# A change to a kernel

A Trainium2 kernel in raw Bass. Each change is traced through the code before it is run; then its result is given, and at the end why.

## The inputs

The reference program's inputs, by name, type and shape:

~~~text
L0_attn_hidden_states: float32 [4, 256, 256]
L0_attn_position_ids: int32 [4, 256]
L0_attn_q_w: float32 [256, 256]
L0_attn_k_w: float32 [256, 256]
L0_attn_v_w: float32 [256, 256]
L0_attn_o_w: float32 [256, 256]
L0_attn_W1: float32 [32, 8, 8]
L0_attn_b1: float32 [32, 1, 8]
L0_attn_ttt_norm_weight: float32 [32, 8]
L0_attn_ttt_norm_bias: float32 [32, 8]
L0_attn_ttt_lr_weight: float32 [32, 1, 256]
L0_attn_ttt_lr_bias: float32 [32, 1]
L0_attn_learnable_token_idx: float32 [16]
L0_attn_post_norm_weight: float32 [256]
L0_attn_post_norm_bias: float32 [256]
L0_ffn_router_gate: float32 [8, 256]
L0_ffn_expert_gate_up: float32 [8, 256, 256]
L0_ffn_expert_down: float32 [8, 128, 256]
~~~

## The kernel

This version passes the check below. Parts that the changes do not touch are left out, as marked.

~~~python
import concourse.bass as bass
from concourse import mybir
from contextlib import ExitStack
F32 = mybir.dt.float32
U32 = mybir.dt.uint32
ALU = mybir.AluOpType
ACT = mybir.ActivationFunctionType
AX = mybir.AxisListType
P = 128
B, L, HS = 4, 256, 256
NH, HD, K = 32, 8, 16
NG = 8
GT = L // NG
KC = HS // P
HH = P // HD
C1 = HD + 1
NE, NI = 8, 128
NF = 2 * B
NS = NF * NE // 2
FIRST_HALF = [0, 3, 2, 3, 3, 3, 4, 4]
SLOTS = [0, 3, 4, 4, 4, 4, 5, 5]
SMALL_WIDTHS = dict(gam=HD, bet=HD, w0=C1 * HD, lrb=1, gam_row=HS, bet_row=HS, lti=K, inv=K, iota=NE, bmask=4,
                    cmask=4, mask_tok=GT, mask_last=GT, post_w=KC, post_b=KC, ident=P, sel=P)
SMALL, SMALL_N = {}, 0
# ... lines 25 to 27 left out
EPS, EPS_IN = 1e-6, 1e-5
F32R = mybir.dt.float32r
TOP = 0xFFFFF000
BR = P + 1
def build(nc, x_bt_d, x_tok_d, small_d, wkv_d, wq_d, wlr_d, wrt_d, gup_d, down_d, wo_d, out_d):
    wblk_d = nc.dram_tensor("w_blocks", [B * KC * BR, P], F32, kind="Internal")
    with ExitStack() as ctx:
        def sb(name, shape, dt=F32):
            return ctx.enter_context(nc.sbuf_tensor(name, shape, dt))
        def sem(name):
            return ctx.enter_context(nc.semaphore(name))
        bank = [ctx.enter_context(nc.psum_tensor(f"bank{i}", [P, 512], F32)) for i in range(8)]
# ... lines 40 to 50 left out
        def part(name):
            a, n = SMALL[name]
            return small[:, a:a + n]
        ident, bmask, cmask, mask_tok, mask_last, iota, inv, lti = (
            part(k) for k in ("ident", "bmask", "cmask", "mask_tok", "mask_last", "iota", "inv", "lti"))
# ... lines 56 to 81 left out
        xqT = sb("xqT", [P, KC, B, L])
        xqm = sb("xqm", [P, 2, KC, B, 4, GT])
        KP = sb("KP", [P, 2, C1, GT])
        QP = sb("QP", [P, 2, HD, GT])
        eta = sb("eta", [P, NG * GT])
        sig = sb("sig", [P, NG * GT])
        W = sb("W", [P, 2, C1 * HD])
        wmean = sb("wmean", [P, C1])
        pr1 = sb("pr1", [P, HD * K * C1])
        pr2 = sb("pr2", [P, C1 * HD * K])
        T = sb("T", [P, 5, HD * K])
        S = sb("S", [P, 3, K])
# ... lines 94 to 99 left out
        hb = sb("hb", [P, 5, HD * K])
        sgb = sb("sgb", [P, HD, GT])
        sgT = sb("sgT", [P, HS])
        sgpad = sb("sgpad", [P, 2, NH, B, HD])
        dW = sb("dW", [P, C1 * HD])
        A = sb("A", [P, 2, 4, KC * B * GT])
# ... lines 106 to 115 left out
        hh = sb("hh", [P, 2, 2, NI])
        hT = sb("hT", [P, 2, 2, P])
        G = sb("G", [P, NF, HS])
        pe_warm = sb("pe_warm", [P, 256])
        warm = sb("warm", [P, 2 * NG])
        xqb = sb("xqb", [P, 2, B, HS])
        zc = x_bt[:, :, :].rearrange("p (u b) c -> p u (b c)", u=2)
        yn = xn[:, :, :].rearrange("p (u b) c -> p u b c", u=2)
        biasr = xn[0:4, :, :].rearrange("p (u b) c -> p u (b c)", u=2)
# ... lines 125 to 133 left out
        osd = sb("osd", [P, B])
        ors = sb("ors", [P, B])
        yT = sb("yT", [P, 2, KC, P])
        def flat(a):
            return a.rearrange("p a b c -> p (a b c)") if len(a.shape) == 4 else a.rearrange("p a b -> p (a b)")
        sgpad_flat = sgpad[:, :, :, :, :].rearrange("p r h b d -> p (r h b d)")
        gup = (sgpad_flat, flat(G[:, :, :]))
        xnL = sgpad_flat.rearrange("p (k b t) -> p k b t", k=KC, b=B)
        top = flat(x_bt[:, :, :])
        splits = [(gup[0], flat(gup_hi[:, 0]), flat(gup_lo[:, 0])), (gup[1], flat(gup_hi[:, 1]), flat(gup_lo[:, 1])),
                  (sgpad_flat, flat(xnL_hi[:, :, :, :]), flat(xnL_lo[:, :, :, :]))]
        names = """warm x_a x_b small wkv wq wlr wrt gup0 gup1 down wo xt
            dve0 pool0 var std xn xnT xnTc kch kchc qch qchc eta etaT sig wt
            pair0 pair0T rows rowsc xqb route gap s12 wx rdve
            zero_w zero_d top hi split queries pair pair_done sc scored mask masked chain vrc rstd sg w w_saved w_loaded b_saved
            sgT sgp z0 z zc gu gact h hTp hT y g
            zg zv zs post0 ov os yn yTp yT o res fin out"""
        S_ = {n: sem("s_" + n) for n in names.split()}
        ROWS = slice(0, P)
        block = ctx.enter_context(nc.Block())
        def f_bank(f):
            return 2 + f % 4
        @block.sync
        def _(sp):
            sp.dma_start(x_bt[:, 0:4, :], x_bt_d[:, 0:4, :]).then_inc(S_["x_a"], 16)
            sp.dma_start(x_bt[:, 4:8, :], x_bt_d[:, 4:8, :]).then_inc(S_["x_b"], 16)
            sp.dma_start(wq[:, :, :], wq_d).then_inc(S_["wq"], 16)
            sp.dma_start(wrt[:, :, :], wrt_d).then_inc(S_["wrt"], 16)
            for k in range(KC):
                sp.dma_start(gup[k], gup_d[:, k]).then_inc(S_[f"gup{k}"], 16)
            sp.wait_ge(S_["zero_w"], 1)
# ... lines 165 to 168 left out
            def save_w(j):
                sp.wait_ge(S_["w"], 2 * j + 1)
                if j:
                    sp.wait_ge(S_["w_loaded"], 16 * j)
                sp.dma_start(bass.AP(wblk_d, 0, [[HD * P + HD, P], [P, HD], [1, HD]]),
                             W[:, 0, 0:HD * HD].rearrange("p (c d) -> p c d", d=HD)).then_inc(S_["w_saved"], 16)
            def load_w(j):
                sp.wait_ge(S_["w_saved"], 16 * (j + 1))
                if j >= 2:
                    sp.wait_ge(S_["z0"], j - 1)
                sp.dma_start(wblk[:, j % 2, :, :],
                             bass.AP(wblk_d, 0, [[P, P], [BR * P, B * KC], [1, P]])).then_inc(S_["w_loaded"], 16)
            def save_b(j):
                if j:
                    sp.wait_ge(S_["b_saved"], 64 * j)
                else:
                    sp.wait_ge(S_["xnT"], 4)
                for b in range(B):
                    sp.dma_start(biasr[j % 4:j % 4 + 1, j // 4, :].rearrange("p (h b d) -> p b h d", b=B, d=HD)[:, b],
                                 W[b * NH:b * NH + NH, 0, HD * HD:]).then_inc(S_["b_saved"], 16)
            save_w(0)
            load_w(0)
            save_b(0)
            for j in range(NG):
                if j + 1 < NG:
                    save_w(j + 1)
                if j + 1 < NG:
                    load_w(j + 1)
                if j + 1 < NG:
                    save_b(j + 1)
                if j == 7:
                    sp.wait_ge(S_["sc"], 4 * NG)
                    sp.dma_start(x_tok[:, :, :], x_tok_d).then_inc(S_["xt"], 16)
            for f in range(0, NF, 2):
# ... lines 203 to 206 left out
        def _(pool):
            mask_bc = mask[:, :].unsqueeze(1).broadcast_to([P, KC * B, GT])
            def mask_scores(j, i):
                pool.wait_ge(S_["scored"], 4 * j + i)
                scores = A[:, j % 2, i - 1, :].rearrange("p (h t) -> p h t", t=GT)
                pool.tensor_tensor(scores, scores, mask_bc, ALU.mult).then_inc(S_["masked"], 1)
            pool.memset(pe_warm[:, :], 0.0).then_inc(S_["warm"], 1)
# ... lines 214 to 216 left out
            def link(ins):
                n[0] += 1
                ins.then_inc(S_["pool0"], 1)
                pool.wait_ge(S_["pool0"], n[0])
            def centre(full, tree, m):
                v = full.rearrange("p (m d) -> p m d", d=HD)
                t4 = tree.rearrange("p (m d) -> p m d", d=4)
                link(pool.tensor_tensor(t4, v[:, :, 0:4], v[:, :, 4:8], ALU.add))
                link(pool.tensor_tensor(t4[:, :, 0:2], t4[:, :, 0:2], t4[:, :, 2:4], ALU.add))
                link(pool.tensor_tensor(t4[:, :, 0:1], t4[:, :, 0:1], t4[:, :, 1:2], ALU.add))
                link(pool.tensor_scalar(t4[:, :, 0:1], t4[:, :, 0:1], -1.0 / HD, 0.0, ALU.mult, ALU.add))
                return pool.tensor_tensor(v, v, t4[:, :, 0:1].broadcast_to([P, m, HD]), ALU.add)
            pool.wait_ge(S_["small"], 16)
            link(pool.tensor_tensor(grow[:, :], gam_row, bet_row, ALU.mult))
            link(centre(grow[:, :], growtree[:, :], NH))
            pool.wait_ge(S_["wkv"], 16)
            link(pool.tensor_tensor(wt[:, :, :], wk, wv, ALU.subtract))
            link(pool.tensor_tensor(wt[:, :, :], wt[:, :, :], gam_row.unsqueeze(1).broadcast_to([P, KC, HS]), ALU.mult))
            centre(wt[:, :, :].rearrange("p a b -> p (a b)"), wtree[:, :], KC * NH).then_inc(S_["wt"], 1)
            pool.memset(wblk[:, 0, :, :], 0.0).then_inc(S_["zero_w"], 1)
            def masked_queries(j):
                pool.wait_ge(S_["qchc"], 2 + 2 * (j // 4))
                if j >= 2:
                    pool.wait_ge(S_["sc"], 4 * (j - 1))
                for h in range(4):
                    pool.tensor_scalar(xqm[:, j % 2, :, :, h, :], xqT[:, :, :, GT * j:GT * j + GT],
                                       cmask[:, h:h + 1], 0.0, ALU.mult, ALU.add).then_inc(S_["queries"], 1)
            def hidden_product(i):
                pool.wait_ge(S_["gact"], 3 * (i + 1))
                if i >= 2:
                    pool.wait_ge(S_["hTp"], i - 1)
                pool.tensor_tensor(hh[:, i % 2, :, :], gate[:, i % 2, :, :], upw[:, i % 2, :, :],
                                   ALU.mult).then_inc(S_["h"], 1)
            def half_scale(u):
                for k in range(2):
                    pool.wait_ge(S_["zc"], 4 * u + 4)
                    if u:
                        pool.wait_ge(S_["yn"], 2 * (k + 1))
                    pool.tensor_tensor(zg[:, k, :].rearrange("p (b c) -> p b c", c=HS),
                                       zc[:, u, 512 * k:512 * k + 512].rearrange("p (b c) -> p b c", c=HS),
                                       gam_row.unsqueeze(1).broadcast_to([P, 2, HS]), ALU.mult).then_inc(S_["zg"], 1)
            def pad_grads(j):
                pool.wait_ge(S_["sgT"], j + 1)
                if j >= 2:
                    pool.wait_ge(S_["z"], 2 * (j - 1))
                for hf in range(KC):
                    heads = slice(HH * hf, HH * hf + HH)
                    pool.tensor_tensor(sgpad[:, j % 2, heads, :, :],
                                       sgT[:, :].rearrange("p (h d) -> p h d", d=HD)[:, heads].unsqueeze(2)
                                       .broadcast_to([P, HH, B, HD]),
                                       bmask.unsqueeze(1).unsqueeze(3).broadcast_to([P, HH, B, HD]),
                                       ALU.mult).then_inc(S_["sgp"], 1)
            def residual(f):
                pool.wait_ge(S_["res"], f + 1)
                pool.tensor_tensor(G[:, f, :], G[:, f, :], x_tok[:, f, :], ALU.add).then_inc(S_["fin"], 1)
            def lower_half(n):
                full, _, lo = splits[n]
                pool.wait_ge(S_["top"], n + 1)
                pool.tensor_tensor(lo.bitcast(F32R), full, top, ALU.subtract).then_inc(S_["split"], 1)
            lower_half(0)
            masked_queries(0)
            masked_queries(1)
            pool.wait_ge(S_["mask"], 1)
            lower_half(1)
            for i in range(1, 4):
                mask_scores(0, i)
            lower_half(2)
            mask_scores(0, 4)
            pool.wait_ge(S_["route"], 1)
            slot = 0
            for j in range(NG):
                if 1 < j + 1 < NG:
                    masked_queries(j + 1)
                if j == 1:
                    pool.wait_ge(S_["rowsc"], 4)
                    for u in range(2):
                        pool.tensor_tensor(xqb[:, u, :, :], xqb[:, u, :, :],
                                           bet_row.unsqueeze(1).broadcast_to([P, B, HS]), ALU.add).then_inc(S_["xqb"], 1)
                if j == 6:
                    half_scale(0)
                if not j:
                    continue
                mask_scores(j, 1)
                hidden_product(slot)
                mask_scores(j, 2)
                pad_grads(j - 1)
                mask_scores(j, 3)
                hidden_product(slot + 1)
                mask_scores(j, 4)
                for i in range(slot + 2, slot + SLOTS[j]):
                    hidden_product(i)
                slot += SLOTS[j]
            pad_grads(NG - 1)
            for i in range(slot, NS):
                hidden_product(i)
                if i == slot:
                    half_scale(1)
            pool.wait_ge(S_["xt"], 16)
            for f in range(NF):
                residual(f)
        @block.scalar
        def _(act):
            act.dma_start(small[:, :], small_d).then_inc(S_["small"], 16)
            act.dma_start(wkv[:, :, :, :], wkv_d).then_inc(S_["wkv"], 16)
            act.dma_start(wlr[:, :, :], wlr_d).then_inc(S_["wlr"], 16)
            def input_std(u):
                act.wait_ge(S_["var"], u + 1)
                if u == 0:
                    act.wait_ge(S_["dve0"], 3)
                act.activation(std_in[:, 4 * u:4 * u + 4], mv[:, 4 * u:4 * u + 4, 1], ACT.Sqrt,
                               bias=eps_in[:, 0:1]).then_inc(S_["std"], 1)
            def xn_out(u):
                for k in range(KC):
                    i = 2 * u + k
                    act.wait_ge(S_["xnT"], i + 1)
                    act.copy(xnT[:, k, 4 * u:4 * u + 4, :].rearrange("p j t -> p (j t)"), bank[4 + i][:, :]).then_inc(S_["xnTc"], 1)
            def keys_out(n, bk, first, end):
                for hf in range(KC):
                    act.wait_ge(S_["kch"], 2 * n + hf + 1)
                    act.copy(xkT[:, hf, first:end, :].rearrange("p j t -> p (j t)"),
                             bank[bk + hf][:, P * (first % 4):P * (first % 4) + P * (end - first)]).then_inc(S_["kchc"], 1)
            def queries_out(u):
                for hf in range(KC):
                    act.wait_ge(S_["qch"], 2 * u + hf + 1)
                    act.copy(xqT[:, hf, :, P * u:P * u + P].rearrange("p b (j t) -> p j b t", t=GT),
                             bank[hf][:, :].rearrange("p (j b t) -> p j b t", j=4, b=B)).then_inc(S_["qchc"], 1)
            def rates(u):
                act.wait_ge(S_["etaT"], u + 1)
                act.activation(sig[:, P * u:P * u + P], eta[:, P * u:P * u + P], ACT.Sigmoid,
                               bias=lrb).then_inc(S_["sig"], 1)
            def query_rows(u):
                for i in range(2 * u, 2 * u + 2):
                    act.wait_ge(S_["rows"], i + 1)
                    act.copy(xqb[:, u, :, P * (i % 2):P * (i % 2) + P],
                             bank[4 + i % 2][:, :].rearrange("p (b c) -> p b c", b=B)).then_inc(S_["rowsc"], 1)
            def high_half(n):
                act.wait_ge(S_["top"], n + 1)
                act.copy(splits[n][1].bitcast(F32R), top).then_inc(S_["hi"], 1)
            def scores_out(j, i):
                act.wait_ge(S_["sc"], 4 * j + i)
                act.activation(A[:, j % 2, i - 1, :], bank[2 + (j + i) % 2][:, 0:256], ACT.Identity,
                               bias=one[:, 0:1]).then_inc(S_["scored"], 1)
            def step_std(n):
                act.wait_ge(S_["vrc"], n + 1)
                act.activation(rr[:, 0, :], rr[:, 1, :], ACT.Sqrt).then_inc(S_["rstd"], 1)
            def expert_slot(i):
                f, e = divmod(i, 4)
                if i < NS:
                    bk = bank[4 + i % 2][:, :].rearrange("p (e g i) -> p e g i", e=2, g=2)
                    act.wait_ge(S_["gu"], i + 1)
                    if i >= 2:
                        act.wait_ge(S_["h"], i - 1)
                    act.activation(gate[:, i % 2, :, :], bk[:, :, 0, :], ACT.Silu).then_inc(S_["gact"], 1)
                    for r in range(2):
                        act.activation(upw[:, i % 2, r, :], bk[:, r, 1, :], ACT.Copy,
                                       scale=wexp[:, f, 2 * e + r:2 * e + r + 1]).then_inc(S_["gact"], 1)
                if 1 <= i <= NS:
                    act.wait_ge(S_["hTp"], i)
                    if i >= 3:
                        act.wait_ge(S_["y"], i - 2)
                    act.copy(hT[:, (i - 1) % 2, :, :].rearrange("p e t -> p (e t)"), bank[6][:, 0:2 * P]).then_inc(S_["hT"], 1)
                if i >= 5 and e == 1:
                    act.wait_ge(S_["y"], i - 1)
                    act.activation(G[:, f - 1, :], bank[7][:, 0:HS], ACT.Silu).then_inc(S_["g"], 1)
            def preload_sqrt(n):
                act.activation(warm[:, n:n + 1], eps[:, :], ACT.Sqrt)
            def half_out(u):
                if u:
                    act.wait_ge(S_["zv"], 2)
                views = (zsq.rearrange("p w (k h d) -> p (w k) h d", k=2, d=HD),
                         x_bt[:, 4 * u:4 * u + 4, :].rearrange("p b (h d) -> p b h d", d=HD))
                for view, func in zip(views, (ACT.Square, ACT.Copy)):
                    for k in range(2):
                        if func == ACT.Square:
                            act.wait_ge(S_["z"], 8 * u + 6 + k + 1)
                        act.activation(view[:, :, HH * k:HH * k + HH, :].rearrange("p b h d -> p h b d"),
                                       bank[k][:, :].rearrange("p (h b d) -> p h b d", b=B, d=HD), func
                                       ).then_inc(S_["zc"], 1)
            def norm_z(u):
                for k in range(2):
                    act.wait_ge(S_["zv"], 2 * u + k + 1)
                    act.activation(zs[:, k, :], zv[:, k, :], ACT.Sqrt, bias=eps[:, 0:1], scale=1.0 / HD).then_inc(S_["zs"], 1)
            def norm_o(u):
                for k in range(2):
                    act.wait_ge(S_["ov"], 2 * u + k + 1)
                    act.activation(osd[:, 2 * k:2 * k + 2], omv[:, 2 * k:2 * k + 2, 1], ACT.Sqrt,
                                   bias=eps[:, 0:1]).then_inc(S_["os"], 1)
            def post_rows(f):
                act.wait_ge(S_["yTp"], f + 1)
                if f >= 2:
                    act.wait_ge(S_["o"], f - 1)
                for k in range(KC):
                    act.activation(yT[:, f % 2, k, :], bank[f_bank(f)][:, P * k:P * k + P], ACT.Identity,
                                   scale=post_w[:, k:k + 1], bias=post_b[:, k:k + 1]).then_inc(S_["yT"], 1)
            input_std(0)
            input_std(1)
            xn_out(0)
            keys_out(0, 2, 0, 1)
            rates(0)
            keys_out(1, 0, 1, 4)
            preload_sqrt(0)
            step_std(0)
            queries_out(0)
            high_half(0)
            xn_out(1)
            keys_out(2, 0, 4, 8)
            scores_out(0, 1)
            scores_out(0, 2)
            step_std(1)
            scores_out(0, 3)
            act.wait_ge(S_["split"], 1)
            for k in range(KC):
                for u in range(2):
                    act.copy(xnL[:, k, :, P * u:P * u + P].rearrange("p b (j t) -> p j b t", t=GT),
                             xnT[:, k, 4 * u:4 * u + 4, :].rearrange("p j (b t) -> p j b t", b=B)).then_inc(S_["xnTc"], 1)
            query_rows(0)
            scores_out(0, 4)
            high_half(1)
            queries_out(1)
            step_std(2)
            high_half(2)
            query_rows(1)
            rates(1)
            act.wait_ge(S_["gap"], 1)
            act.activation(s12[:, 0, :], gap[:, :], ACT.Sigmoid).then_inc(S_["s12"], 1)
            act.activation(s12[:, 1, :], gap[:, :], ACT.Sigmoid, scale=-1.0).then_inc(S_["s12"], 1)
            preload_sqrt(1)
            scores_out(1, 1)
            step_std(3)
            slot = 0
            for j in range(1, NG):
                if j > 2:
                    step_std(2 * j)
                if j == 5:
                    half_out(0)
                scores_out(j, 2)
                if j == 1:
                    act.wait_ge(S_["wx"], 1)
                    expert_slot(0)
                scores_out(j, 3)
                expert_slot(slot + 1)
                scores_out(j, 4)
                for i in range(slot + 2, slot + FIRST_HALF[j]):
                    expert_slot(i)
                if j > 1:
                    preload_sqrt(2 * j)
                    step_std(2 * j + 1)
                for i in range(slot + FIRST_HALF[j], slot + SLOTS[j]):
                    expert_slot(i)
                slot += SLOTS[j]
                if j == 1:
                    preload_sqrt(3)
                    step_std(4)
                if j + 1 < NG:
                    scores_out(j + 1, 1)
                    expert_slot(slot)
                if 1 < j < NG - 1:
                    preload_sqrt(2 * j + 1)
            norm_z(0)
            expert_slot(slot)
            half_out(1)
            norm_o(0)
            norm_z(1)
            for i in range(slot + 1, NS):
                expert_slot(i)
            post_rows(0)
            expert_slot(NS)
            post_rows(1)
            norm_o(1)
            post_rows(2)
            post_rows(3)
            expert_slot(NS + 1)
            for f in range(4, NF):
                post_rows(f)
        @block.vector
        def _(v):
            n0 = [0]
            def link(ins, semaphore=S_["dve0"], count=n0):
                count[0] += 1
                ins.then_inc(semaphore, 1)
                v.wait_ge(semaphore, count[0])
# ... lines 498 to 500 left out
            def input_stats(u):
                v.wait_ge(S_["x_b" if u else "x_a"], 16)
                for j in range(4 * u, 4 * u + 4):
                    ins = v.bn_stats(stats[:, j, :], x_bt[:, j, :])
                link(ins)
                for j in range(4 * u, 4 * u + 4):
                    ins = v.bn_aggr(mv[:, j, :], stats[:, j, :])
                ins.then_inc(S_["var"], 1)
            def input_norm(u):
                v.wait_ge(S_["std"], u + 1)
                link(v.reciprocal(rstd_in[:, 4 * u:4 * u + 4], std_in[:, 4 * u:4 * u + 4]))
                for j in range(4 * u, 4 * u + 4):
                    v.tensor_scalar(xn[:, j, :], x_bt[:, j, :], mv[:, j, 0:1], rstd_in[:, j:j + 1],
                                    ALU.subtract, ALU.mult).then_inc(S_["xn"], 1)
# ... lines 515 to 521 left out
            v.tensor_tensor(W[:, 0, :].rearrange("p (c d) -> p c d", d=HD), w0.rearrange("p (c d) -> p c d", d=HD),
                            wmean[:, :].unsqueeze(2).broadcast_to([P, C1, HD]), ALU.add).then_inc(S_["w"], 1)
            link(v.tensor_tensor(tok[:, :], inv, lti, ALU.add))
            link(v.tensor_scalar(tok[:, :], tok[:, :], 0.0, None, ALU.max))
            input_norm(1)
            link(v.tensor_scalar(ntok[:, :], tok[:, K - 1:K], -1.0 / HD, None, ALU.mult))
            link(v.tensor_tensor(mask[:, :].rearrange("p (m t) -> p m t", t=K),
                                 mask_tok.rearrange("p (m t) -> p m t", t=K),
                                 tok[:, :].unsqueeze(1).broadcast_to([P, 2, K]), ALU.mult))
            link(v.tensor_scalar(mask2[:, :], mask_last, tok[:, K - 1:K], None, ALU.mult))
            v.tensor_tensor(mask[:, :], mask[:, :], mask2[:, :], ALU.add).then_inc(S_["mask"], 1)
            def rates_to_pairs(u):
                v.wait_ge(S_["eta"], u + 1)
                v.transpose(eta[:, P * u:P * u + P], bank[7][:, P * u:P * u + P]).then_inc(S_["etaT"], 1)
            def group_to_pairs(ring, bk):
                v.transpose(KP[:, ring, 0:HD, :],
                            bk[:, 0:256].rearrange("p (h c) -> p c h", c=HD))
                return v.transpose(QP[:, ring, :, :],
                                   bk[:, 256:512].rearrange("p (h c) -> p c h", c=HD))
            r0 = [0]
            def route_gap():
                v.wait_ge(S_["route"], 1)
                logits = bank[6][:, 256:256 + NF * NE].rearrange("p (f e) -> p f e", e=NE)
                for f in range(NF):
                    ins = v.max(mx[:, f, :], logits[:, f, :])
                link(ins, S_["rdve"], r0)
                v.tensor_tensor(gap[:, :], mx[:, :, 0], mx[:, :, 1], ALU.subtract).then_inc(S_["gap"], 1)
                for f in range(NF):
                    ins = v.max_index(mi[:, f, :], mx[:, f, :], logits[:, f, :])
                link(ins, S_["rdve"], r0)
                link(v.tensor_copy(mif[:, :, :], mi[:, :, 0:2]), S_["rdve"], r0)
            def route_weights():
                for k in range(2):
                    link(v.tensor_tensor(oh[:, k, :, :], iota.unsqueeze(1).broadcast_to([P, NF, NE]),
                                         mif[:, :, k:k + 1].broadcast_to([P, NF, NE]), ALU.is_equal), S_["rdve"], r0)
                v.wait_ge(S_["s12"], 2)
                for k in range(2):
                    link(v.tensor_tensor(oh[:, k, :, :], oh[:, k, :, :],
                                         s12[:, k, :].unsqueeze(2).broadcast_to([P, NF, NE]), ALU.mult), S_["rdve"], r0)
                v.tensor_tensor(wexp[:, :, :], oh[:, 0, :, :], oh[:, 1, :, :], ALU.add).then_inc(S_["wx"], 1)
            OPS = 16
            def minibatch(j, ring, m, fill, last=False):
# ... lines 564 to 567 left out
                chain = S_["chain"]
                done = lambda k: v.wait_ge(chain, n * OPS + k)
                dt = lambda a: a.rearrange("p (d t) -> p d t", d=HD)
                b3 = lambda a: a.unsqueeze(1).broadcast_to([P, HD, K])
# ... lines 572 to 575 left out
                v.tensor_tensor(pr1[:, :].rearrange("p (d t c) -> p d t c", d=HD, t=K),
                                kp.rearrange("p c t -> p t c").unsqueeze(1).broadcast_to([P, HD, K, C1]),
                                Wn.rearrange("p (c d) -> p d c", d=HD).unsqueeze(2).broadcast_to([P, HD, K, C1]),
                                ALU.mult).then_inc(chain, 1)
                fill(0)
                done(1)
                v.tensor_reduce(T[:, 0, :], pr1[:, :].rearrange("p (a c) -> p a c", c=C1), AX.X,
                                ALU.add).then_inc(chain, 1)
                done(2)
                v.tensor_tensor(xx, x, x, ALU.mult).then_inc(chain, 1)
                v.tensor_tensor(u, x, g2[:, :].unsqueeze(2).broadcast_to([P, HD, K]), ALU.mult).then_inc(chain, 1)
                done(3)
                v.tensor_reduce(sxx[:, :], xx.rearrange("p d t -> p t d"), AX.X, ALU.add).then_inc(chain, 1)
                v.tensor_tensor(pq, x, qn, ALU.mult).then_inc(chain, 1)
                done(5)
                v.tensor_scalar(var[:, :], sxx[:, :], 1.0 / HD, EPS, ALU.mult, ALU.add).then_inc(chain, 1)
                v.tensor_tensor(ux, x, u, ALU.mult).then_inc(chain, 1)
                done(7)
                v.reciprocal(rr[:, 1, :], var[:, :]).then_inc(S_["vrc"], 1)
                done(8)
                v.tensor_reduce(S[:, :, :], T[:, 1:4, :].rearrange("p k (d t) -> p k t d", d=HD), AX.X,
                                ALU.add).then_inc(chain, 1)
                fill(1)
                v.wait_ge(S_["rstd"], n + 1)
                v.tensor_tensor(cf[:, 3:0:-2, :], rr[:, :, :], sg_n.unsqueeze(1).broadcast_to([P, 2, K]),
                                ALU.mult).then_inc(chain, 1)
                done(9)
                v.tensor_tensor(rs[:, :, :], rr[:, :, :], S[:, 1:3, :], ALU.mult).then_inc(chain, 1)
                done(10)
                v.tensor_tensor(dt(hb[:, 2, :]), qn, b3(cf[:, 3, :]), ALU.mult).then_inc(chain, 1)
                done(11)
                v.tensor_tensor(S[:, 1, :], rs[:, 0, :], rs[:, 1, :], ALU.add).then_inc(chain, 1)
                done(13)
                v.scalar_tensor_tensor(out=cf[:, 2::-2, :], in0=S[:, 0:2, :], scalar=-1.0 / HD,
                                       in1=cf[:, 1:2, :].broadcast_to([P, 2, K]),
                                       op0=ALU.mult, op1=ALU.mult).then_inc(chain, 1)
                done(14)
                v.tensor_tensor(hb[:, 0:2, :].rearrange("p k (d t) -> p k d t", d=HD),
                                T[:, 0:2, :].rearrange("p k (d t) -> p k d t", d=HD),
                                cf[:, 0:2, :].unsqueeze(2).broadcast_to([P, 2, HD, K]), ALU.mult).then_inc(chain, 1)
                v.tensor_tensor(dt(hb[:, 3, :]), dt(hb[:, 2, :]), b3(cf[:, 2, :]), ALU.add).then_inc(chain, 1)
                done(15)
                v.tensor_tensor(dt(hb[:, 4, :]), dt(hb[:, 0, :]), dt(hb[:, 1, :]), ALU.add).then_inc(S_["sg"], 1)
                v.wait_ge(S_["sg"], 4 * n + 1)
                sg = sgb[:, :, K * m:K * m + K]
                v.tensor_tensor(sg, dt(hb[:, 4, :]), dt(hb[:, 3, :]), ALU.add).then_inc(S_["sg"], 1)
                if last:
                    v.wait_ge(S_["sg"], 4 * n + 2)
                    return
                v.wait_ge(S_["sg"], 4 * n + 2)
                v.tensor_tensor(pr2[:, :].rearrange("p (c d t) -> p c d t", c=C1, d=HD),
                                kp.unsqueeze(2).broadcast_to([P, C1, HD, K]),
                                sg.unsqueeze(1).broadcast_to([P, C1, HD, K]), ALU.mult).then_inc(S_["sg"], 1)
                fill(2)
                v.wait_ge(S_["sg"], 4 * n + 3)
                v.tensor_reduce(dW[:, :], pr2[:, :].rearrange("p (a t) -> p a t", t=K), AX.X,
                                ALU.add).then_inc(S_["sg"], 1)
                if m == 1:
                    v.wait_ge(S_["w_saved"], 16 * (j + 1))
                    v.wait_ge(S_["b_saved"], 64 * (j + 1))
                v.wait_ge(S_["sg"], 4 * n + 4)
                v.scalar_tensor_tensor(out=W[:, 1 - m, :], in0=dW[:, :], scalar=ntok[:, 0:1], in1=Wn,
                                       op0=ALU.mult, op1=ALU.add).then_inc(S_["w"], 1)
            def upper_half(n):
                if n < 2:
                    v.wait_ge(S_[f"gup{n}"], 16)
                else:
                    v.wait_ge(S_["xnTc"], 8)
                if n:
                    v.wait_ge(S_["split"], n)
                    v.wait_ge(S_["hi"], n)
                v.tensor_scalar(top.bitcast(U32), splits[n][0].bitcast(U32), TOP, None, ALU.bitwise_and).then_inc(S_["top"], 1)
            def group(j, ring, between=None, late=None, last=False):
                def next_pairs(i):
                    if i == 0 and not last:
                        if isinstance(j, int) and j == 0:
                            upper_half(0)
                        v.wait_ge(S_["pair"], j + 1)
                        group_to_pairs(1 - ring, bank[2 + ring]).then_inc(S_["pair_done"], 1)
                    if i == 1 and isinstance(j, int) and j == 1:
                        upper_half(2)
                minibatch(j, ring, 0, next_pairs)
                if between:
                    between()
                minibatch(j, ring, 1, lambda i: late() if late and i == 1 else None, last)
                if not isinstance(j, int) or j:
                    v.wait_ge(S_["sgp"], 2 * j)
                v.transpose(sgT[:, :].rearrange("p (h d) -> p d h", d=HD),
                            sgb[:, :, :].rearrange("p d t -> p (d t)")).then_inc(S_["sgT"], 1)
            def half_variance(u):
                for k in range(2):
                    v.wait_ge(S_["zc"], 4 * u + 2)
                    v.tensor_reduce(zv[:, k, :], zsq[:, k, :].rearrange("p (a d) -> p a d", d=HD), AX.X,
                                    ALU.add).then_inc(S_["zv"], 1)
            def half_out_rows(u):
                p0 = post_count
                for k in range(2):
                    v.wait_ge(S_["zs"], 2 * u + k + 1)
                    link(v.reciprocal(zr[:, k, :], zs[:, k, :]), S_["post0"], p0)
                    v.wait_ge(S_["zg"], 2 * u + k + 1)
                    link(v.tensor_tensor(o[:, k, :].rearrange("p (a d) -> p a d", d=HD),
                                         zg[:, k, :].rearrange("p (a d) -> p a d", d=HD),
                                         zr[:, k, :].unsqueeze(2).broadcast_to([P, 64, HD]), ALU.mult), S_["post0"], p0)
                    v.wait_ge(S_["xqb"], 2)
                    link(v.tensor_tensor(o[:, k, :], o[:, k, :],
# ... lines 681 to 687 left out
            def half_normalise(u):
                p0 = post_count
                for k in range(2):
                    v.wait_ge(S_["os"], 2 * u + k + 1)
                    link(v.reciprocal(ors[:, 2 * k:2 * k + 2], osd[:, 2 * k:2 * k + 2]), S_["post0"], p0)
                    for b in range(2):
                        i = 2 * k + b
                        v.tensor_scalar(yn[:, u, i, :], o[:, k, HS * b:HS * b + HS], omv[:, i, 0:1], ors[:, i:i + 1],
                                        ALU.subtract, ALU.mult).then_inc(S_["yn"], 1)
            def gate_rows():
                for f in range(NF):
                    v.wait_ge(S_["o"], f + 1)
                    v.wait_ge(S_["g"], f + 1)
                    v.tensor_tensor(G[:, f, :], bank[f_bank(f)][:, 256:512], G[:, f, :], ALU.mult).then_inc(S_["res"], 1)
# ... lines 702 to 709 left out
            def routing():
                rates_to_pairs(1)
                route_gap()
# ... lines 713 to 727 left out
        def _(pe):
# ... lines 729 to 732 left out
            def xn_channels(u):
                for k in range(KC):
                    for jj in range(4):
                        j = 4 * u + jj
                        pe.wait_ge(S_["xn"], j + 1)
                        ins = pe.transpose(bank[4 + 2 * u + k][:, P * jj:P * jj + P], xn[:, j, P * k:P * k + P], ident)
                    ins.then_inc(S_["xnT"], 1)
            def channels(w, base, u, name, first=0, end=4):
                for hf in range(KC):
                    for k in range(KC):
                        ins = pe.matmul(bank[base + hf][:, P * first:P * end], w[:, k, P * hf:P * hf + P],
                                        xnT[:, k, 4 * u + first:4 * u + end, :].rearrange("p j t -> p (j t)"),
                                        start=(k == 0), stop=(k == KC - 1))
                    ins.then_inc(S_[name], 1)
            def rates(u):
                for j in range(4 * u, 4 * u + 4):
                    for k in range(KC):
                        ins = pe.matmul(bank[7][:, NH * j:NH * j + NH], xnT[:, k, j, :], wlr[:, k, :],
                                        start=(k == 0), stop=(k == KC - 1))
                ins.then_inc(S_["eta"], 1)
            def pair_rows(j, bk):
                for hf in range(KC):
                    pe.transpose(bk[:, P * hf:P * hf + P], xkT[:, hf, j, :], ident)
                for k in range(KC):
                    pe.matmul(bk[:, 256:512], xnT[:, k, j, :], wt[:, k, :], start=(k == 0), stop=False)
                return pe.matmul(bk[:, 256:512], ones_row[:, :], grow[0:1, :], start=False, stop=True)
            def tile(j, i):
                c = 5 * j + i
                bk = bank[2 + c % 2]
                if i == 2 and j + 1 < NG:
                    pe.wait_ge(S_["pair_done"], j + 1)
                elif i == 2:
                    pass
                elif c >= 2:
                    pe.wait_ge(S_["scored"], 4 * j + i - 2 if i > 2 else 4 * (j - 1) + 3 + i)
                if i == 0:
                    pair_rows(j + 1, bk).then_inc(S_["pair"], 1)
                else:
                    q = i - 1
                    pe.wait_ge(S_["queries"], 4 * (j + 1))
                    for hf in range(KC):
                        for b in range(B):
                            ins = pe.matmul(bk[32 * b:32 * b + 32, P * hf:P * hf + P],
                                            xkT[32 * q:32 * q + 32, hf, j, GT * b:GT * b + GT],
                                            xqm[32 * q:32 * q + 32, j % 2, hf, b, :, :].rearrange("p h t -> p (h t)"),
                                            start=True, stop=True)
                    ins.then_inc(S_["sc"], 1)
            def query_rows(u):
                pe.wait_ge(S_["qchc"], 2 * (u + 1))
                if u:
                    pe.wait_ge(S_["rowsc"], 2)
                for hf in range(KC):
                    for b in range(B):
                        ins = pe.transpose(bank[4 + hf][:, P * b:P * b + P], xqT[:, hf, b, P * u:P * u + P], ident)
                    ins.then_inc(S_["rows"], 1)
            def expert_slot(i):
                if i < NS:
                    f, e = divmod(i, 4)
                    u, b = divmod(f, B)
                    if i >= 2:
                        pe.wait_ge(S_["gact"], 3 * (i - 1))
                    else:
                        pe.wait_ge(S_["rowsc"], 4)
                        pe.wait_ge(S_["split"], 3)
                        pe.wait_ge(S_["hi"], 3)
                    terms = [(x, w, k) for k in range(KC) for x, w in ((xnL_hi, gup_hi), (xnL_hi, gup_lo), (xnL_lo, gup_hi))]
                    for n, (x, w, k) in enumerate(terms):
                        ins = pe.matmul(bank[4 + i % 2][:, :], x[:, k, b, P * u:P * u + P].bitcast(F32R),
                                        w[:, k, 2 * e:2 * e + 2, :].rearrange("p e i -> p (e i)").bitcast(F32R),
                                        start=(n == 0), stop=(n == len(terms) - 1))
                    ins.then_inc(S_["gu"], 1)
                if 1 <= i <= NS:
                    pe.wait_ge(S_["h"], i)
                    if i >= 2:
                        pe.wait_ge(S_["hT"], i - 1)
                    for r in range(2):
                        ins = pe.transpose(bank[6][:, P * r:P * r + P], hh[:, (i - 1) % 2, r, :], ident)
                    ins.then_inc(S_["hTp"], 1)
                if i >= 2:
                    f, e = divmod(i - 2, 4)
                    pe.wait_ge(S_["hT"], i - 1)
                    if i == 2:
                        pe.wait_ge(S_["down"], 16)
                    if e == 0 and f:
                        pe.wait_ge(S_["g"], f)
                    for r in range(2):
                        ins = pe.matmul(bank[7][:, 0:HS], hT[:, i % 2, r, :], down[:, 2 * e + r, :],
                                        start=(e == 0 and r == 0), stop=(e == 3 and r == 1))
                    ins.then_inc(S_["y"], 1)
            def group_start(j):
                pe.wait_ge(S_["w_loaded"], 16 * (j + 1))
                if j == 0:
                    pe.wait_ge(S_["qchc"], 4)
                if j == 4:
                    pe.wait_ge(S_["zc"], 4)
                rows_j = slice(32 * (j % 4), 32 * (j % 4) + 32)
                for hf in range(KC):
                    for b in range(B):
                        ins = pe.matmul(bank[hf][rows_j, :].rearrange("p (h b d) -> p h b d", b=B, d=HD)[:, :, b, :],
                                        xqT[:, hf, b, GT * j:GT * j + GT], wblk[:, j % 2, KC * b + hf, :],
                                        start=(b == 0), stop=False, skip_group_check=True)
                ins.then_inc(S_["z0"], 1)
            def group_end(j):
                pe.wait_ge(S_["masked"], 4 * (j + 1))
                rows_j = slice(32 * (j % 4), 32 * (j % 4) + 32)
                for h in range(NH):
                    hf, r = divmod(h, HH)
                    q, c = r // 4, GT * (4 * hf + r % 4)
                    if r == 0:
                        pe.wait_ge(S_["sgp"], 2 * j + hf + 1)
                    ins = pe.matmul(bank[hf][rows_j, 4 * HD * r:4 * HD * r + 4 * HD], A[:, j % 2, q, c:c + GT],
                                    sgpad[:, j % 2, h, :, :].rearrange("p b d -> p (b d)"),
                                    start=False, stop=(j % 4 == 3 and r == HH - 1), skip_group_check=True)
                    if r == HH - 1:
                        ins.then_inc(S_["z"], 1)
            def half_bias(u):
                pe.wait_ge(S_["b_saved"], 256 * (u + 1))
                for k in range(2):
                    pe.matmul(bank[k][:, :], sel, biasr[:, u, 512 * k:512 * k + 512],
                              start=False, stop=False, skip_group_check=True)
            def post_channels(f):
                pe.wait_ge(S_["yn"], f + 1)
                if f >= 4:
                    pe.wait_ge(S_["res"], f - 3)
                for k in range(KC):
                    ins = pe.transpose(bank[f_bank(f)][:, P * k:P * k + P], yn[:, f // 4, f % 4, P * k:P * k + P], ident)
                ins.then_inc(S_["yTp"], 1)
            def project(f):
                pe.wait_ge(S_["yT"], 2 * (f + 1))
                for k in range(KC):
                    ins = pe.matmul(bank[f_bank(f)][:, 256:512], yT[:, f % 2, k, :], wo[:, k, :],
                                    start=(k == 0), stop=(k == KC - 1))
                ins.then_inc(S_["o"], 1)
# ... lines 866 to 880 left out
            xn_channels(1)
            pe.wait_ge(S_["qchc"], 2)
            pe.wait_ge(S_["xnTc"], 4)
            channels(wk, 0, 1, "kch")
# ... lines 885 to 901 left out
            query_rows(1)
            slot = 0
            for j in range(1, NG):
                last = slot + SLOTS[j]
# ... lines 906 to 926 left out
            for i in range(slot, NS):
                expert_slot(i)
                if i == slot:
                    group_end(NG - 1)
            pe.wait_ge(S_["gact"], 3 * NS)
            for f in range(4):
                post_channels(f)
# ... lines 934 to 941 left out
def kernel(**inputs):
# ... lines 943 to 946 left out
    def in_major(w):
        return w.T.reshape(KC, P, -1).transpose(1, 0, 2)
    def rep(w):
        return np.broadcast_to(w.reshape(1, -1), (P, w.size))
    def pairs(w):
        return np.broadcast_to(w.reshape(1, NH, -1), (B, NH, w.size // NH)).reshape(P, -1)
    def half_tiles(x):
        return x.reshape(B, 2, P, HS).transpose(2, 1, 0, 3).reshape(P, NF, HS)
    x = a["L0_attn_hidden_states"]
    gu = a["L0_ffn_expert_gate_up"].reshape(NE, KC, P, NI, 2).transpose(2, 1, 0, 4, 3).reshape(P, KC, NE, 2 * NI)
# ... lines 957 to 981 left out
    aps = [nc.dram_tensor(k, w.shape, F32, kind="ExternalInput").ap() for k, w in arrays.items()]
    out = nc.dram_tensor("out", (P, NF, HS), F32, kind="ExternalOutput").ap()
# ... lines 984 to 987 left out
~~~

## The check

Each version is built for the chip and then run in the instruction-level simulator with its race detector on. The run must end, and the outputs must be finite and agree with the reference within bounds. A version can fail by a data race, a semaphore race, a deadlock, NaN or inf, wrong values, a read of memory that it has not written, or a refusal by the build. The simulator fills memory that was never written with NaN and refuses most reads of bytes that still belong to an earlier tile.

## Change 1, to the kernel above

~~~diff
--- before.py
+++ after.py
@@ -146,7 +146,7 @@
             dve0 pool0 var std xn xnT xnTc kch kchc qch qchc eta etaT sig wt
             pair0 pair0T rows rowsc xqb route gap s12 wx rdve
             zero_w zero_d top hi split queries pair pair_done sc scored mask masked chain vrc rstd sg w w_saved w_loaded b_saved
-            sgT sgp z0 z zc gu gact h hTp hT y g
+            sgT sgp z0 z zc gu gact h hTp hT y g queries_a
             zg zv zs post0 ov os yn yTp yT o res fin out"""
         S_ = {n: sem("s_" + n) for n in names.split()}
         ROWS = slice(0, P)
@@ -235,9 +235,7 @@
             centre(wt[:, :, :].rearrange("p a b -> p (a b)"), wtree[:, :], KC * NH).then_inc(S_["wt"], 1)
             pool.memset(wblk[:, 0, :, :], 0.0).then_inc(S_["zero_w"], 1)
             def masked_queries(j):
-                pool.wait_ge(S_["qchc"], 2 + 2 * (j // 4))
-                if j >= 2:
-                    pool.wait_ge(S_["sc"], 4 * (j - 1))
+                pool.wait_ge(S_["qchc"], 2)
                 for h in range(4):
                     pool.tensor_scalar(xqm[:, j % 2, :, :, h, :], xqT[:, :, :, GT * j:GT * j + GT],
                                        cmask[:, h:h + 1], 0.0, ALU.mult, ALU.add).then_inc(S_["queries"], 1)
@@ -255,17 +253,12 @@
                     pool.tensor_tensor(zg[:, k, :].rearrange("p (b c) -> p b c", c=HS),
                                        zc[:, u, 512 * k:512 * k + 512].rearrange("p (b c) -> p b c", c=HS),
                                        gam_row.unsqueeze(1).broadcast_to([P, 2, HS]), ALU.mult).then_inc(S_["zg"], 1)
-            def pad_grads(j):
-                pool.wait_ge(S_["sgT"], j + 1)
-                if j >= 2:
-                    pool.wait_ge(S_["z"], 2 * (j - 1))
-                for hf in range(KC):
-                    heads = slice(HH * hf, HH * hf + HH)
-                    pool.tensor_tensor(sgpad[:, j % 2, heads, :, :],
-                                       sgT[:, :].rearrange("p (h d) -> p h d", d=HD)[:, heads].unsqueeze(2)
-                                       .broadcast_to([P, HH, B, HD]),
-                                       bmask.unsqueeze(1).unsqueeze(3).broadcast_to([P, HH, B, HD]),
-                                       ALU.mult).then_inc(S_["sgp"], 1)
+            def window(j, i):
+                n = 2 * j + i // 2
+                if i % 2:
+                    pool.wait_ge(S_["sg"], 4 * n + 3)
+                else:
+                    pool.wait_ge(S_["chain"], 16 * n + 1)
             def residual(f):
                 pool.wait_ge(S_["res"], f + 1)
                 pool.tensor_tensor(G[:, f, :], G[:, f, :], x_tok[:, f, :], ALU.add).then_inc(S_["fin"], 1)
@@ -285,8 +278,6 @@
             pool.wait_ge(S_["route"], 1)
             slot = 0
             for j in range(NG):
-                if 1 < j + 1 < NG:
-                    masked_queries(j + 1)
                 if j == 1:
                     pool.wait_ge(S_["rowsc"], 4)
                     for u in range(2):
@@ -296,17 +287,14 @@
                     half_scale(0)
                 if not j:
                     continue
-                mask_scores(j, 1)
-                hidden_product(slot)
-                mask_scores(j, 2)
-                pad_grads(j - 1)
-                mask_scores(j, 3)
-                hidden_product(slot + 1)
-                mask_scores(j, 4)
-                for i in range(slot + 2, slot + SLOTS[j]):
+                for i in range(4):
+                    window(j, i)
+                    if i < SLOTS[j]:
+                        hidden_product(slot + i)
+                    mask_scores(j, i + 1)
+                for i in range(slot + 4, slot + SLOTS[j]):
                     hidden_product(i)
                 slot += SLOTS[j]
-            pad_grads(NG - 1)
             for i in range(slot, NS):
                 hidden_product(i)
                 if i == slot:
@@ -408,6 +396,19 @@
                 for k in range(KC):
                     act.activation(yT[:, f % 2, k, :], bank[f_bank(f)][:, P * k:P * k + P], ACT.Identity,
                                    scale=post_w[:, k:k + 1], bias=post_b[:, k:k + 1]).then_inc(S_["yT"], 1)
+            def masked_queries(j):
+                act.wait_ge(S_["qchc"], 2 + 2 * (j // 4))
+                act.wait_ge(S_["sc"], 4 * (j - 1))
+                for h in range(4):
+                    act.activation(xqm[:, j % 2, :, :, h, :], xqT[:, :, :, GT * j:GT * j + GT], ACT.Copy,
+                                   scale=cmask[:, h:h + 1]).then_inc(S_["queries_a"], 1)
+            def pad_grads(j):
+                act.wait_ge(S_["sgT"], j + 1)
+                if j >= 2:
+                    act.wait_ge(S_["z"], 2 * (j - 1))
+                for b in range(B):
+                    act.activation(sgpad[:, j % 2, :, b, :], sgT[:, :].rearrange("p (h d) -> p h d", d=HD), ACT.Copy,
+                                   scale=bmask[:, b:b + 1]).then_inc(S_["sgp"], 1)
             input_std(0)
             input_std(1)
             xn_out(0)
@@ -445,7 +446,10 @@
             step_std(3)
             slot = 0
             for j in range(1, NG):
+                if j == 1:
+                    pad_grads(0)
                 if j > 2:
+                    pad_grads(j - 1)
                     step_std(2 * j)
                 if j == 5:
                     half_out(0)
@@ -459,12 +463,16 @@
                 for i in range(slot + 2, slot + FIRST_HALF[j]):
                     expert_slot(i)
                 if j > 1:
+                    if j + 1 < NG:
+                        masked_queries(j + 1)
                     preload_sqrt(2 * j)
                     step_std(2 * j + 1)
                 for i in range(slot + FIRST_HALF[j], slot + SLOTS[j]):
                     expert_slot(i)
                 slot += SLOTS[j]
                 if j == 1:
+                    masked_queries(2)
+                    pad_grads(1)
                     preload_sqrt(3)
                     step_std(4)
                 if j + 1 < NG:
@@ -472,6 +480,7 @@
                     expert_slot(slot)
                 if 1 < j < NG - 1:
                     preload_sqrt(2 * j + 1)
+            pad_grads(NG - 1)
             norm_z(0)
             expert_slot(slot)
             half_out(1)
@@ -659,7 +668,7 @@
                     between()
                 minibatch(j, ring, 1, lambda i: late() if late and i == 1 else None, last)
                 if not isinstance(j, int) or j:
-                    v.wait_ge(S_["sgp"], 2 * j)
+                    v.wait_ge(S_["sgp"], j * 4)
                 v.transpose(sgT[:, :].rearrange("p (h d) -> p d h", d=HD),
                             sgb[:, :, :].rearrange("p d t -> p (d t)")).then_inc(S_["sgT"], 1)
             def half_variance(u):
@@ -769,7 +778,10 @@
                     pair_rows(j + 1, bk).then_inc(S_["pair"], 1)
                 else:
                     q = i - 1
-                    pe.wait_ge(S_["queries"], 4 * (j + 1))
+                    if j < 2:
+                        pe.wait_ge(S_["queries"], 4 * (j + 1))
+                    else:
+                        pe.wait_ge(S_["queries_a"], 4 * (j - 1))
                     for hf in range(KC):
                         for b in range(B):
                             ins = pe.matmul(bk[32 * b:32 * b + 32, P * hf:P * hf + P],
@@ -839,7 +851,7 @@
                     hf, r = divmod(h, HH)
                     q, c = r // 4, GT * (4 * hf + r % 4)
                     if r == 0:
-                        pe.wait_ge(S_["sgp"], 2 * j + hf + 1)
+                        pe.wait_ge(S_["sgp"], 4 * (j + 1))
                     ins = pe.matmul(bank[hf][rows_j, 4 * HD * r:4 * HD * r + 4 * HD], A[:, j % 2, q, c:c + GT],
                                     sgpad[:, j % 2, h, :, :].rearrange("p b d -> p (b d)"),
                                     start=False, stop=(j % 4 == 3 and r == HH - 1), skip_group_check=True)
~~~

### Trace

1. The hunks, in order.
- a. New semaphore `queries_a`.
- b. Pool `masked_queries`: waits become `qchc >= 2` only; `xqm`, `xqT`, `queries`.
- c. Pool `pad_grads` removed (waits `sgT`, `z`); new `window(j, i)` waits on `chain >= 16n+1` or `sg >= 4n+3`, n = 2j + i//2.
- d. Pool loop no longer calls `masked_queries(j + 1)`.
- e. Pool loop: `window`, `hidden_product(slot + i)`, `mask_scores(j, i + 1)`; `hh`, `A`, `gact`, `h`, `scored`, `masked`.
- f. ScalarE gains `masked_queries` (Copy, scale `cmask`, `queries_a`) and `pad_grads` (four Copies into `sgpad`, scale `bmask`, `sgp`).
- g. ScalarE calls `pad_grads(0)`, `pad_grads(j - 1)`, `masked_queries(j + 1)`, `masked_queries(2)`, `pad_grads(1)`, `pad_grads(7)`.
- h. VectorE waits `sgp >= 4j`.
- i. PE `tile` waits `queries` or `queries_a >= 4(j-1)`.
- j. PE `group_end` waits `sgp >= 4(j+1)`.

2. Counts. Pads are issued for groups 0, 1 (at j=1), 2 to 6 (at j=3 to 7) and 7, four increments each: `sgp` = 4(j+1) after group j, which agrees with h and j. Queries are issued for 2 (j=1) and 3 to 7 (j=2 to 6): `queries_a` = 4(j-1) after group j, giving 4, ..., 24, which agrees with i. Pool runs only j=0 and 1, where the old waits were also `qchc >= 2` and no `sc` wait.

3. Can the `window` targets be reached? The printed `minibatch` has 16 `chain` increments, equal to `OPS = 16`. The definition of `n` is in lines left out; the printed waits, such as `4 * n + k` and `n * OPS + k`, are the basis. With `last`, n=15: the function does `v.wait_ge(S_["sg"], 4 * n + 2)` and then `return`. Minibatches 0 to 14 give 4 increments each, 60, and minibatch 15 gives 2, so `sg` ends at 62. `window(7, 3)` has n = 14 + 1 = 15 and waits for `sg >= 63`. No printed instruction supplies a 63rd increment. The call with `last=True` is among lines left out, but `group` uses `not last` to skip the pairs of a next group, and no group 8 exists. Pool then stops before `hidden_product(27)` (slot 24 + 3) and `mask_scores(7, 4)`, `group_end(7)` waits for `masked >= 32`, and the run hangs. That is certain on every schedule that gets this far.

4. Is there an earlier cycle? j=1, slot 0, ScalarE order: `step_std(3)`, `pad_grads(0)`, `scores_out(1,2)`, `expert_slot(0)`, `scores_out(1,3)`, `expert_slot(1)`, `scores_out(1,4)`, `expert_slot(2)`, `masked_queries(2)`, `pad_grads(1)`, `step_std(4)`. `expert_slot(1)` waits `hTp >= 1`, which needs `h >= 1`, behind `window(1,0)`: `chain >= 33`, the start of minibatch 2, with `step_std(2)` already issued. `expert_slot(2)` waits `hTp >= 2`, so `h >= 2`, behind `window(1,1)`: `sg >= 11`, minibatch 2, reachable. `pad_grads(1)` needs `sgT >= 2`, which needs minibatch 3 (`step_std(3)` issued) and `sgp >= 4` (issued). No cycle on the printed lines.

5. j=2, slot 3. ScalarE has run `step_std(4)`, then `expert_slot(3)` waits `hTp >= 3`, so `hidden_product(2)`, behind `window(1,2)`, `chain >= 49`, which is met. `expert_slot(4)` needs `hTp >= 4`, so `hidden_product(3)`, behind `window(1,3)` (`sg >= 15`) and `window(2,0)` (`chain >= 65`), both met. FIRST_HALF[2]=2, so `step_std(5)` follows. `expert_slot(5)` needs `hidden_product(4)` (`sg >= 19`, n=4); `expert_slot(6)` needs `hidden_product(5)` (`chain >= 81`). `expert_slot(7)` at the end needs `hidden_product(6)`: `window(2,3)`, `sg >= 23`, n=5, possible after `step_std(5)`. But `mask_scores(2,3)` and the rest need only `scored`, already issued. This trip closes.

6. j=3, slot 7. `pad_grads(2)` waits `sgT >= 3` and `z >= 2`, then `step_std(6)`. `expert_slot(8)` needs `hidden_product(7)` (`chain >= 97`), and `expert_slot(9)` needs `hidden_product(8)` (`sg >= 27`, n=6), both served by `step_std(6)`. `step_std(7)` follows, and later slots need n=7. For j=6 and 7, FIRST_HALF=4: at j=6, slot 19, `expert_slot(22)` needs `hidden_product(21)`, behind `window(6,2)`: `chain >= 209`, the first instruction of n=13, which comes before its `rstd` wait. That needs the end of n=12 only. The PE order in lines 906 to 926 is left out, so a cycle through PE cannot be traced; it would also be a hang.

7. Is the new ScalarE operand legal? `xqm[:, j % 2, :, :, h, :]` has shape [P, KC, B, GT] with steps 512, 128, 1; KC and B merge, since 4 × 128 = 512. `xqT[:, :, :, slice]` has steps 1024, 256, 1, which also merge. Unmerged it is three free dims, the same rank as the ScalarE copy in `queries_out` ("p j b t"). A Copy with a [P,1] pointer scale is what the Trainium skill, ScalarE: Activation LUTs, describes as an allowed operand. All operands are SBUF fp32. `sgpad[:, j % 2, :, b, :]` is [P, 32, 8]. No refusal is visible.

8. Races on `xqm`. ScalarE's `masked_queries(2)` overwrites ring 0, written by Pool and read by PE. `act.wait_ge(S_["sc"], 4)` orders it after the group 0 score matmuls, which waited on `queries >= 4`. `xqT` is ScalarE's own write, closed by the `qchc` wait.

9. Races on `sgpad`, aliased as `gup[0]` and `xnL`. `pad_grads(0)` overwrites bytes that ScalarE's `xnL` copies wrote, VectorE's `upper_half(2)` read and Pool's `lower_half(2)` read. Before the change, Pool order stood behind `lower_half(2)`. Now ScalarE has `high_half(2)` waiting `top >= 3`, which covers the VectorE read and, through `xnTc >= 8`, the copies. Is Pool's `lower_half(2)` read ordered before ScalarE's write? ScalarE waits only `split >= 1` directly. `pad_grads(0)` comes before `expert_slot(0)`, whose `gu` wait would carry PE's `split >= 3`. It waits `sgT >= 1`, and no printed VectorE line waits `split >= 3` (`upper_half` waits at most 2). An indirect path is `scores_out(1,1)`, `sc >= 5`; PE lines around `tile(1,1)` (885 to 901 and 906 to 926) are left out, so a wait there on `split >= 3` or `masked` cannot be seen. `tile` itself waits `scored`, `pair_done` and `queries >= 8`, and those queries are issued before `lower_half(2)` on Pool. `step_std(3)` carries VectorE history, whose routing lines wait on PE's `route`. On the printed lines no edge leads from `lower_half(2)` to `pad_grads(0)`, which writes ring 0, the k=0 half of `xnL`. This is an unordered write after read across engines, met at j=1.

10. `sgT` reuse is closed by `sgp >= 4j` before the transpose; `sgpad` ring reuse by `z >= 2(j-1)`. `pad_grads(1)` follows `expert_slot(0)`, so `split >= 3` covers it.

11. Ranking. The hang at `window(7,3)` is certain, `sg` 62 against 63, but comes last. The race of step 9 comes at j=1; an unseen PE wait could close it, yet `expert_slot(0)` with `split >= 3` pairs with ScalarE's later `gu` wait, and `group_end(0)` must follow `pad_grads(0)`, so neither orders it. The detector is expected to report the `sgpad` race before the hang is reached, with the deadlock as the second forecast; a pass is very unlikely.

Verdict before the run: it fails with a data race (chance of passing: 2 in 100).

### Result

The version failed with a data race.

~~~text
RaceCondition: Single-core race (core 0)
WRITE(sgpad) without proper synchronization with prior op READ(sgpad) which is Pool instruction #36, but this WRITE is only synchronized with Pool instructions through #32.
Prior Instruction I-214 :  PL TensorTensor wait:S[s_top]>=3 out=[dt.float32r@xnL_lo_set:[[2048, 128], [1, 2048]]] in=[dt.float32@sgpad_set:[[2048, 128], [1, 2048]], dt.float32@x_bt_set:[[2048, 128], [1, 2048]]] op=AluOpType.subtract  update:S[s_split]++1
Current Instruction I-511 : ACT Activation wait:S[s_sgT]>=1 out=[dt.float32@sgpad_set:[[2048, 128], [32, 32], [1, 8]]] in=[dt.float32@sgT_set:[[256, 128], [1, 256]], 0, dt.float32@small_set+641:[[973, 128], [1, 1]], 0] func=ActivationFunctionType.Copy  update:S[s_sgp]++1
~~~

## Trying a fix

Step 9 found this race: I-511, `pad_grads(0)`, writes `sgpad` synchronized with Pool only through #32, while I-214, Pool #36, is `lower_half(2)`'s read. ScalarE must wait for its third `split`. Step 3's target, 63 against 62, is mended too.

~~~diff
--- before.py
+++ after.py
@@ -257,5 +257,5 @@
                 n = 2 * j + i // 2
                 if i % 2:
-                    pool.wait_ge(S_["sg"], 4 * n + 3)
+                    pool.wait_ge(S_["sg"], min(4 * n + 3, 8 * NG - 2))
                 else:
                     pool.wait_ge(S_["chain"], 16 * n + 1)
@@ -448,4 +448,5 @@
             for j in range(1, NG):
                 if j == 1:
+                    act.wait_ge(S_["split"], 3)
                     pad_grads(0)
                 if j > 2:
~~~

`split >= 3` orders `pad_grads(0)` after `lower_half(2)`, whose needs, `scored >= 3` and `top >= 3`, ScalarE has already passed, so no cycle appears. The cap changes only `window(7, 3)`, to 62, which minibatch 15 reaches after `step_std(15)`; `expert_slot(27)` before it needs only `hidden_product(26)`, behind `chain >= 241`. The remaining risk is a cycle or another race through the PE and VectorE lines left out, which moderately lowers confidence. Chance of passing: 80 in 100.

The patched version passed the check.

The pass confirms that the wait cures the reported race and that `sg` reaches 62; it does not show that the cap was needed, since no run tried the wait without it, and nothing was run on a chip. Given up is ScalarE's freedom to run ahead of `lower_half(2)`. One correction: `expert_slot(27)` does not need "only `hidden_product(26)`"; it also waits for `gu >= 28` and `y >= 25`.

## Why change 1 failed

The Trainium skill, Trainium Architecture — The Big Picture, gives the rule: engines are ordered only by semaphores, so a write after another engine's read needs a wait. Before the change `pad_grads` stood behind the read in Pool's own queue, with several waits between. On a chip a late read would take gradient values into `xnL_lo`. The second rule: a wait must not exceed the highest value that the count reaches.

The trace in hindsight. Step 9 decided it. It rested on left-out PE lines holding no wait that closes the gap, and the message settles that none does. Step 3's count holds on the printed lines, 15 × 4 + 2 = 62 against 4 × 15 + 3 = 63; it rested on the unprinted `n` and `last=True` call. The patched version's wait for 62 agrees with it, but the hang itself was not run. Step 6 left a cycle through PE untraced; the pass of the patched version shows none in the simulator. The build accepted step 7's operands.

To carry over. When a write moves to another engine, list every earlier reader and writer of those bytes on other engines and, off TensorE, on the new engine itself, under each alias of the buffer, above all those on the old engine's queue, and find a semaphore wait, direct or through other engines (for the new engine's own accesses, a wait or an explicit drain), that orders each before the first moved write. For a new wait on a counted semaphore, check that the last trip, with its early return, reaches the value.
